# A change to a kernel

A Trainium2 kernel in Tile for eight cores. Each change is traced through the code before it is run; then its result is given, and at the end why.

## The inputs

From the reference program:

~~~python
kernel_name = 'mk_audio_tower_d1_tok_audfeat512_r4_e307fc'
~~~

The reference program's inputs, by name, type and shape, before any split over the cores:

~~~text
x: bfloat16 [128, 256, 128]
L0_tok_ln_gamma: bfloat16 [128]
L0_tok_ln_beta: bfloat16 [128]
L0_tok_W: bfloat16 [512, 128]
L0_tok_b: bfloat16 [128]
L0_attn_Wq: bfloat16 [128, 128]
L0_attn_Wk: bfloat16 [128, 128]
L0_attn_Wv: bfloat16 [128, 128]
L0_attn_Wb: bfloat16 [8, 128]
L0_attn_mixing: bfloat16 [8, 128]
L0_attn_Wd: bfloat16 [128, 128]
L0_attn_bd: bfloat16 [128]
L0_ffn_w_gating: bfloat16 [128, 6]
L0_ffn_gamma: bfloat16 [128]
L0_ffn_w1: bfloat16 [6, 128, 512]
L0_ffn_w2: bfloat16 [6, 512, 128]
~~~

## The kernel

This version passes the check below.

~~~python
import numpy as np
import concourse.bass as bass
from concourse import mybir
FP = mybir.dt.float32
BF = mybir.dt.bfloat16
HF = mybir.dt.float16
I32 = mybir.dt.int32
ACT = mybir.ActivationFunctionType
OP = mybir.AluOpType
AX = mybir.AxisListType
P = "L0_"
NT, TG = 8, 2
G = NT // TG
TK = TG * 128
H, DH, E, HC = 8, 16, 6, 4
QD = 5
NEWTON1 = (1, 2, 3)
NEWTON = (0, 1)
NEWTON2 = (2, 3)
MD = 4
def input_shard_spec():
    return {"x": (("core_a", "core_b", "hbm"), None, None)}
def _bf(a):
    import ml_dtypes
    return np.ascontiguousarray(a).astype(ml_dtypes.bfloat16)
def _constants():
    a = np.zeros((128, 256), np.float32)
    a[:, 0:128] = np.eye(128)
    a[:, 128:256] = np.eye(128) - 1.0 / 128
    b = np.zeros((128, 256 + 16 + 512 + 12), np.float32)
    for b2 in range(2):
        for t in range(2):
            for k in range(16):
                row = b2 * 32 + t * 16 + k
                b[row, t * 128 + b2 * 64 : t * 128 + b2 * 64 + 64] = 1.0
                b[row, 256 + k] = 1.0
    for h in range(8):
        b[h, 272 + h * 64 : 272 + h * 64 + 64] = 1.0
    b[:, 784:796] = np.tile(np.arange(8, 2, -1), 2)
    return _bf(a), _bf(b)
def kernel(tc, ins, outs):
    nc = tc.nc
    x = ins["x"]
    out = outs[0]
    groups = [list(range(8))]
    ca, cb_ = _constants()
    d_a = nc.inline_tensor(ca, name="c_a")
    d_b = nc.inline_tensor(cb_, name="c_b")
    V, S, T, GP = nc.vector, nc.scalar, nc.tensor, nc.gpsimd
    with (
        tc.sbuf_pool(name="const", bufs=1) as cp,
        tc.sbuf_pool(name="work", bufs=3) as wp,
        tc.sbuf_pool(name="keep", bufs=4) as kp,
        tc.psum_pool(name="psa", bufs=1) as psa,
        tc.psum_pool(name="pss", bufs=2) as pst,
        tc.psum_pool(name="psm", bufs=2) as psm,
        tc.psum_pool(name="psc", bufs=1) as psc,
        tc.psum_pool(name="psy", bufs=2) as psy,
    ):
        with tc.block(schedule_with_timeline_sim=True):
            xs = cp.tile([128, NT, 512], BF, name="xs")
            xv = x.rearrange("b (s four) e -> (b s) (four e)", four=4).rearrange("(t p) f -> p t f", p=128)
            cA = cp.tile([128, 256], BF, name="cA")
            cB = cp.tile([128, 796], BF, name="cB")
            wtok = cp.tile([128, 4, 128], BF, name="wtok")
            wnat = cp.tile([128, 4, 128], BF, name="wnat")
            nat = cp.tile([19, 128], BF, name="nat")
            rows = cp.tile([1, 2, 128], BF, name="rows")
            wg = cp.tile([128, 6], BF, name="wg")
            w1 = cp.tile([128, E, 512], BF, name="w1")
            w2 = cp.tile([128, HC, E, 128], BF, name="w2")
            nc.scalar.dma_start(cA[:], d_a[:, :])
            nc.sync.dma_start(xs[:, 0:2, :], xv[:, 0:2, :])
            nc.scalar.dma_start(wtok[:], ins[P + "tok_W"].rearrange("(j e) d -> e j d", j=4))
            for i, (n, k) in enumerate((("tok_ln_gamma", 1), ("tok_ln_beta", 1), ("ffn_gamma", 1))):
                GP.dma_start(nat[16 + i : 17 + i, :], ins[P + n].rearrange("(o e) -> o e", o=1))
            GP.dma_start(nat[0:8, :], ins[P + "attn_mixing"][:, :])
            GP.dma_start(nat[8:16, :], ins[P + "attn_Wb"][:, :])
            nc.sync.dma_start(xs[:, 2:4, :], xv[:, 2:4, :])
            GP.dma_start(rows[:, 0, :], ins[P + "tok_b"].rearrange("(o e) -> o e", o=1))
            GP.dma_start(rows[:, 1, :], ins[P + "attn_bd"].rearrange("(o e) -> o e", o=1))
            nc.sync.dma_start(xs[:, 4:8, :], xv[:, 4:8, :])
            for i, n in enumerate(["Wq", "Wk", "Wv", "Wd"]):
                nc.sync.dma_start(wnat[:, i, :], ins[P + "attn_" + n][:, :])
            nc.sync.dma_start(cB[:], d_b[:, :])
            nc.sync.dma_start(wg[:], ins[P + "ffn_w_gating"][:, :])
            nc.sync.dma_start(w1[:], ins[P + "ffn_w1"].rearrange("e d h -> d e h"))
            for c in range(HC):
                nc.sync.dma_start(
                    w2[:, c], ins[P + "ffn_w2"].rearrange("e (c p) d -> c p e d", p=128)[c]
                )
            identb = cA[:, 0:128]
            cenb = cA[:, 128:256]
            sel = cB[:, 0:256].rearrange("p (t s) -> p t s", t=2)
            m16 = cB[0:64, 256:272]
            dh1 = cB[:, 272:784]
            tie = cB[:, 784:796].rearrange("p (t e) -> p t e", t=2)
            phases = {}
            def phase(k, inst):
                phases.setdefault(k, []).append(inst)
            LNEXP, EXP, GELU = "natural_log_exp_and_others", "exp_and_others", "gelu_and_others"
            phase(("p", 0), S.preload_act_table_set(LNEXP))
            ones = cp.tile([128, 128], BF, name="ones")
            GP.memset(ones[:], 0.0)
            GP.memset(ones[0:1, :], 1.0)
            brow = cp.tile([128, 128], HF, name="brow")
            bdrow = cp.tile([128, 128], BF, name="bdrow")
            cbTs = cp.tile([128, G, TK], BF, name="cbTs")
            nms = cp.tile([128, 2, 16, 32], BF, name="nms")
            for z_ in (brow, bdrow):
                GP.memset(z_[:], 0.0)
            V.memset(cbTs[:].rearrange("p g t -> p (g t)").bitcast(FP), 0.0)
            V.memset(nms[:].rearrange("p a c l -> p (a c l)").bitcast(FP), 0.0)
            ident = cp.tile([128, 128], HF, name="ident")
            V.tensor_copy(ident[:], identb)
            cen = cp.tile([128, 128], HF, name="cen")
            V.tensor_copy(cen[:], cenb)
            wide = cp.tile([128, 2, 192], HF, name="wide")
            GP.memset(wide[:], 0.0)
            GP.tensor_copy(wide[:, :, 64:128], identb.rearrange("p (m u) -> p u m", u=2))
            def shift(t, u):
                return wide[:, u, 64 - 64 * t : 192 - 64 * t]
            epst = cp.tile([128, 3], FP, name="epst")
            GP.memset(epst[:, 2:3], 1e-6)
            GP.memset(epst[:, 0:1], 1e-5)
            GP.memset(epst[:, 1:2], 1e-10)
            pw = psm.tile([128, 1024], BF, name="pw", tag="m")
            T.transpose(pw[:, 0:19], nat[:], identb[0:19, 0:19])
            col = cp.tile([128, 20], FP, name="col")
            V.tensor_copy(col[:, 0:19], pw[:, 0:19])
            colb = cp.tile([128, 20], BF, name="colb")
            V.tensor_copy(colb[:, 0:19], pw[:, 0:19])
            mixT, gam, fgam = col[:, 0:8], col[:, 16:17], col[:, 18:19]
            wtg = cp.tile([128, 4, 128], HF, name="wtg")
            V.tensor_scalar(wtg[:], wtok[:], gam, None, OP.mult)
            pc = psc.tile([128, 512], FP, name="pc", tag="c")
            T.matmul(pc[:], cen[:], wtg[:].rearrange("p j d -> p (j d)"), start=True, stop=True)
            wtc = cp.tile([128, 4, 128], HF, name="wtc")
            S.copy(wtc[:].rearrange("p j d -> p (j d)"), pc[:])
            pb = pst.tile([128, 512], FP, name="pb", tag="s")
            for j in range(4):
                T.matmul(pb[0:1, 0:128], colb[:, 17:18], wtok[:, j, :], start=(j == 0), stop=(j == 3))
            V.tensor_tensor(brow[0:1, :], pb[0:1, 0:128], rows[:, 0, :], OP.add)
            GP.tensor_copy(bdrow[0:1, :], rows[:, 1, :])
            def rsqrt(ve, n, tag):
                y = wp.tile([128, n], FP, name="y", tag=tag + "y")
                V.tensor_scalar(y[:].bitcast(I32), ve.bitcast(I32), -0.5, float(0x5F375A86), OP.mult, OP.add)
                a = wp.tile([128, n], FP, name="a", tag=tag + "a")
                for _ in range(2):
                    V.tensor_tensor(a[:], y[:], y[:], OP.mult)
                    V.scalar_tensor_tensor(a[:], a[:], -0.5, ve, OP.mult, OP.mult)
                    V.scalar_tensor_tensor(y[:], a[:], 1.5, y[:], OP.add, OP.mult)
                return y
            wT = cp.tile([128, 4, 128], BF, name="wT")
            wc = cp.tile([128, 392], HF, name="wc")
            def prepare():
                pv = psy.tile([128, 512], BF, name="pv", tag="y")
                for i in range(4):
                    T.transpose(pv[:, i * 128 : (i + 1) * 128], wnat[:, i, :], identb)
                S.copy(wT[:].rearrange("p i d -> p (i d)"), pv[:])
                pq = psy.tile([128, 512], FP, name="pq", tag="y")
                T.matmul(pq[:, 0:384], cenb, wT[:, 0:3, :].rearrange("p i d -> p (i d)"), start=True, stop=True)
                T.matmul(pq[:, 384:392], cenb, colb[:, 8:16], start=True, stop=True)
                S.copy(wc[:], pq[:, 0:392])
                yield
            hs, xTs, atts, h2s, fTs = {}, {}, {}, {}, {}
            A, C, M, SC, Y = (psa, "a"), (psc, "c"), (psm, "m"), (pst, "s"), (psy, "y")
            STAGE1 = (A, C, Y, Y)
            STAGE4 = (C, A, SC, M)
            def stage1(g):
                n = TG * 4
                st = wp.tile([128, n, 6], FP, name="st")
                for t in range(TG):
                    for j in range(4):
                        V.bn_stats(st[:, t * 4 + j, :], xs[:, g * TG + t, j * 128 : (j + 1) * 128])
                q = wp.tile([128, n], FP, name="q")
                dm = wp.tile([128, n], FP, name="dm")
                V.tensor_tensor(dm[:], st[:, :, 1], st[:, :, 4], OP.subtract)
                if g not in NEWTON1:
                    V.tensor_tensor(q[:], st[:, :, 2], st[:, :, 5], OP.add)
                    V.scalar_tensor_tensor(dm[:], dm[:], 32.0, dm[:], OP.mult, OP.mult)
                    V.tensor_tensor(q[:], q[:], dm[:], OP.add)
                    r = wp.tile([128, n], FP, name="r")
                    phase(("t", g), S.activation(r[:], q[:], ACT.Ln, scale=1.0 / 128, bias=epst[:, 2:3]))
                    phase(("t", g), S.activation(r[:], r[:], ACT.Exp, scale=-0.5))
                else:
                    V.scalar_tensor_tensor(q[:], st[:, :, 2], 128 * 1e-6, st[:, :, 5], OP.add, OP.add)
                    V.scalar_tensor_tensor(dm[:], dm[:], 0.25, dm[:], OP.mult, OP.mult)
                    V.scalar_tensor_tensor(q[:], q[:], 1.0 / 128, dm[:], OP.mult, OP.add)
                    r = rsqrt(q[:], n, "tk")
                yield
                xr = wp.tile([128, TG, 4, 128], HF, name="xr")
                for t in range(TG):
                    if g < 1 and t == 1:
                        for j in range(4):
                            V.tensor_scalar(xr[:, t, j, :], xs[:, g * TG + t, j * 128 : (j + 1) * 128],
                                            r[:, t * 4 + j : t * 4 + j + 1], None, OP.mult)
                        continue
                    GP.tensor_tensor(
                        xr[:, t], xs[:, g * TG + t, :].rearrange("p (j e) -> p j e", j=4),
                        r[:, t * 4 : t * 4 + 4].unsqueeze(2).broadcast_to([128, 4, 128]), OP.mult,
                    )
                yield
                pool, tag = STAGE1[g]
                pt = pool.tile([128, 1024], HF, name="pt", tag=tag)
                for t in range(TG):
                    for j in range(4):
                        k = t * 4 + j
                        T.transpose(pt[:, k * 128 : (k + 1) * 128], xr[:, t, j, :], ident[:])
                xnT = wp.tile([128, 1024], HF, name="xnT")
                if g < 2:
                    for t in range(TG):
                        S.copy(xnT[:, t * 512 : (t + 1) * 512], pt[:, t * 512 : (t + 1) * 512])
                else:
                    S.copy(xnT[:], pt[:])
                yield
                hps = pool.tile([128, 512], FP, name="hps", tag=tag)
                for t in range(TG):
                    ht = hps[:, t * 128 : (t + 1) * 128]
                    for j in range(4):
                        k = t * 4 + j
                        T.matmul(ht, xnT[:, k * 128 : (k + 1) * 128], wtc[:, j, :], start=(j == 0), stop=False)
                    T.matmul(ht, ones[:], brow[:], start=False, stop=True)
                h = kp.tile([128, TG, 128], FP, name="h")
                phase(("s", g), S.activation(h[:].rearrange("p t d -> p (t d)"), hps[:, 0:TK], ACT.Gelu))
                hs[g] = h
            def transposed(o, name, pool, tag):
                pt1 = pool.tile([128, 1024], HF, name="pt1", tag=tag)
                for t in range(TG):
                    T.transpose(pt1[:, t * 128 : (t + 1) * 128], o[:, t, :], ident[:])
                oT = wp.tile([128, TK], HF, name=name)
                S.copy(oT[:], pt1[:, 0:TK])
                return oT
            def aggregate(src, tag):
                st = wp.tile([128, TG, 6], FP, name="st1", tag=tag + "st")
                mv = wp.tile([128, TG, 2], FP, name="mv", tag=tag + "mv")
                for t in range(TG):
                    V.bn_stats(st[:, t, :], src[:, t, :])
                    V.bn_aggr(mv[:, t, :], st[:, t, :])
                return mv
            def stage2(g):
                h = hs[g]
                mv = aggregate(h, "l1")
                if g in NEWTON:
                    ve = wp.tile([128, TG], FP, name="ve1")
                    V.tensor_scalar(ve[:], mv[:, :, 1], 1e-5, None, OP.add)
                    r = rsqrt(ve[:], TG, "l1")
                else:
                    ln = wp.tile([128, TG], FP, name="ln1")
                    phase(("r", g), S.activation(ln[:], mv[:, :, 1], ACT.Ln, bias=epst[:, 0:1]))
                    r = wp.tile([128, TG], FP, name="r1")
                    phase(("r", g), S.activation(r[:], ln[:], ACT.Exp, scale=-0.5))
                o = wp.tile([128, TG, 128], HF, name="x1")
                GP.tensor_tensor(o[:], h[:], r[:].unsqueeze(2).broadcast_to([128, TG, 128]), OP.mult)
                xT = transposed(o, "xT", psa, "a")
                yield
                qkp = psa.tile([128, 512], FP, name="qkp", tag="a")
                T.matmul(qkp[:, 0:TK], wc[:, 0:128], xT[:], start=True, stop=True)
                T.matmul(qkp[:, TK : 2 * TK], wc[:, 128:256], xT[:], start=True, stop=True)
                qkT = wp.tile([128, 2, TK], BF, name="qkT")
                S.copy(qkT[:].rearrange("p a t -> p (a t)"), qkp[:])
                yield
                vps = psa.tile([128, 512], FP, name="vps", tag="a")
                for t in range(TG):
                    T.matmul(vps[:, t * 128 : (t + 1) * 128], xT[:, t * 128 : (t + 1) * 128], wc[:, 256:384],
                             start=True, stop=True)
                T.matmul(vps[0:8, TK : 2 * TK], wc[:, 384:392], xT[:], start=True, stop=True)
                yield
                vx = wp.tile([128, TG, H, DH + 1], BF, name="vx")
                GP.memset(vx[:, :, :, DH : DH + 1], 1.0)
                S.copy(vx[:, :, :, 0:DH], vps[:, 0:TK].rearrange("p (t h d) -> p t h d", t=TG, h=H))
                cbT = cbTs[:, g, :]
                S.copy(cbT[0:8, :], vps[0:8, TK : 2 * TK])
                qh = wp.tile([128, H, TK], BF, name="qh")
                GP.tensor_tensor(
                    qh[:, QD:H, :], qkT[:, 0, :].unsqueeze(1).broadcast_to([128, H - QD, TK]),
                    mixT[:, QD:H].unsqueeze(2).broadcast_to([128, H - QD, TK]), OP.mult,
                )
                for hh in range(QD):
                    V.tensor_scalar(qh[:, hh, :], qkT[:, 0, :], mixT[:, hh : hh + 1], None, OP.mult)
                atts[g] = (qkT, vx, cbT, qh)
            def stage3(g):
                qkT, vx, cbT, qh = atts[g]
                sps = []
                m1 = wp.tile([128, TG * 16], BF, name="mx1")
                for t in range(TG):
                    sp = (psy if g % 2 else pst).tile([128, 512], FP, name="sp", tag="y" if g % 2 else "s")
                    T.matmul(sp[:], cbT[:, t * 128 : (t + 1) * 128], dh1, start=True, stop=True, skip_group_check=True)
                    for b2 in range(2):
                        c0 = t * 128 + b2 * 64
                        T.matmul(sp[b2 * 64 : b2 * 64 + 64, :], qkT[:, 1, c0 : c0 + 64], qh[:, :, c0 : c0 + 64],
                                 start=False, stop=True, skip_group_check=True)
                    V.tensor_reduce(m1[:, t * 16 : (t + 1) * 16], sp[:].rearrange("p (c l) -> p c l", l=32), AX.X, OP.max,
                                    apply_transpose=True)
                    sps.append(sp)
                yield
                mps = psm.tile([128, 1024], BF, name="mps", tag="m")
                T.transpose(mps[0:32, 0:128], m1[:], identb)
                neg = wp.tile([64, 32], BF, name="neg")
                for b2 in range(2):
                    V.tensor_reduce(
                        neg[b2 * 32 : b2 * 32 + 32, :],
                        mps[0:32, b2 * 64 : b2 * 64 + 64].rearrange("p (s l) -> p l s", s=2),
                        AX.X, OP.max, negate=True,
                    )
                nm = nms[:, g % 2]
                GP.tensor_tensor(
                    nm[0:64], m16.unsqueeze(2).broadcast_to([64, 16, 32]),
                    neg[:].unsqueeze(1).broadcast_to([64, 16, 32]), OP.mult,
                )
                yield
                cx = psm.tile([128, TG, H, DH + 1], FP, name="cx", tag="m")
                for t in range(TG):
                    sp = sps[t]
                    T.matmul(sp[:], sel[:, t, :], nm.rearrange("p c l -> p (c l)"),
                             start=False, stop=True, skip_group_check=True)
                    pT = wp.tile([128, H, 64], BF, name="pT")
                    phase(("a", g), S.activation(pT[:].rearrange("p h l -> p (h l)"), sp[:], ACT.Exp, scale=0.25))
                    for hh in range(H):
                        for b2 in range(2):
                            b = slice(b2 * 64, b2 * 64 + 64)
                            T.matmul(cx[b, t, hh, :], pT[b, hh, :], vx[b, t, hh, :], start=True, stop=True)
                yield
                rc = wp.tile([128, TG, H], FP, name="rc")
                V.reciprocal(rc[:], cx[:, :, :, DH])
                ctx = kp.tile([128, TG, 128], HF, name="ctx")
                V.tensor_tensor(
                    ctx[:].rearrange("p t (h d) -> p (t h) d", h=H),
                    cx[:].rearrange("p t h d -> p (t h) d")[:, :, 0:DH],
                    rc[:].rearrange("p t h -> p (t h)").unsqueeze(2).broadcast_to([128, TG * H, DH]), OP.mult,
                )
                h2s[g] = ctx
            def stage4(g):
                ctx, h = h2s[g], hs[g]
                pool, tag = STAGE4[g]
                cT = transposed(ctx, "cT", pool, tag)
                yield
                ops = pool.tile([128, 512], FP, name="ops", tag=tag)
                for t in range(TG):
                    ot = ops[:, t * 128 : (t + 1) * 128]
                    T.matmul(ot, cT[:, t * 128 : (t + 1) * 128], wT[:, 3, :], start=True, stop=False)
                    T.matmul(ot, ones[:], bdrow[:], start=False, stop=True)
                h2 = kp.tile([128, TG, 128], FP, name="h2")
                V.tensor_tensor(
                    h2[:].rearrange("p t d -> p (t d)"), ops[:, 0:TK], h[:].rearrange("p t d -> p (t d)"), OP.add
                )
                mv = aggregate(h2, "l2")
                h2h = wp.tile([128, TG, 128], HF, name="h2h")
                GP.tensor_copy(h2h[:], h2[:])
                if g in NEWTON2:
                    ve = wp.tile([128, 2, TG], FP, name="ve2")
                    V.tensor_scalar(ve[:, 0, :], mv[:, :, 1], 1.0 + 1e-5, 1e-10, OP.mult, OP.add)
                    V.tensor_scalar(ve[:, 1, :], mv[:, :, 1], 1e-5, None, OP.add)
                    rr = rsqrt(ve[:].rearrange("p a t -> p (a t)"), 2 * TG, "l2")
                else:
                    ln = wp.tile([128, 2, TG], FP, name="ln2")
                    phase(("g", g), S.activation(ln[:, 0, :], mv[:, :, 1], ACT.Ln, scale=1.0 + 1e-5, bias=epst[:, 1:2]))
                    rr = wp.tile([128, TG], FP, name="rr")
                    phase(("g", g), S.activation(rr[:], ln[:, 0, :], ACT.Exp, scale=-0.5))
                    phase(("g", g), S.activation(ln[:, 1, :], mv[:, :, 1], ACT.Ln, bias=epst[:, 0:1]))
                o = wp.tile([128, TG, 128], HF, name="x2")
                for t in range(TG):
                    V.tensor_scalar(o[:, t, :], h2[:, t, :], mv[:, t, 0:1], rr[:, t : t + 1], OP.subtract, OP.mult)
                yield
                pt2 = pool.tile([128, 1024], HF, name="pt2", tag=tag)
                for t in range(TG):
                    T.transpose(pt2[:, t * 128 : (t + 1) * 128], o[:, t, :], ident[:])
                pq2 = pt2[:, 0:TK].rearrange("p (q u) -> p u q", u=2)
                fT = wp.tile([128, TK], HF, name="fT")
                S.copy(fT[:].rearrange("p (u q) -> p u q", u=2), pq2)
                fg = wp.tile([128, TK], HF, name="fg")
                S.activation(fg[:].rearrange("p (u q) -> p u q", u=2), pq2, ACT.Copy, scale=fgam)
                rt = wp.tile([128, TG], FP, name="rt")
                rth = wp.tile([128, TG], HF, name="rth")
                if g in NEWTON2:
                    V.tensor_tensor(rt[:], ve[:, 0, :], rr[:, 0:TG], OP.mult)
                    V.tensor_tensor(rth[:], rt[:], rr[:, TG : 2 * TG], OP.mult)
                else:
                    V.tensor_tensor(rt[:], ln[:, 0, :], ln[:, 1, :], OP.subtract)
                    phase(("g", g), S.activation(rth[:], rt[:], ACT.Exp, scale=0.5))
                yield
                lps = pool.tile([128, 512], FP, name="lps", tag=tag)
                for u in range(2):
                    T.matmul(lps[:, u * 6 : u * 6 + 6], fT[:, u * 128 : (u + 1) * 128], wg[:], start=True, stop=True)
                for u in range(2):
                    for t in range(TG):
                        T.matmul(lps[:, 16 + u : 17 + u], shift(t, u), rth[:, t : t + 1], start=(t == 0), stop=(t == TG - 1))
                lv = lps[:, 0 : TG * 6].rearrange("p (t e) -> p t e", t=TG)
                def bc(a):
                    return a.unsqueeze(2).broadcast_to([128, TG, 6])
                l1 = wp.tile([128, TG], FP, name="gl1")
                V.tensor_reduce(l1[:], lv, AX.X, OP.max)
                mk = wp.tile([128, TG, 6], FP, name="mk")
                for t in range(TG):
                    V.scalar_tensor_tensor(mk[:, t, :], lv[:, t, :], l1[:, t : t + 1], tie[:, t, :], OP.is_ge, OP.mult)
                kx = wp.tile([128, TG], BF, name="kx")
                V.tensor_reduce(kx[:], mk[:], AX.X, OP.max)
                yield
                kps = pool.tile([128, 512], FP, name="kps", tag=tag)
                for t in range(TG):
                    T.matmul(kps[:, t * 128 : (t + 1) * 128], kx[:, t : t + 1].broadcast_to([128, 128]), identb,
                             start=True, stop=True)
                kb = wp.tile([128, TK], HF, name="kb")
                S.copy(kb[:], kps[:, 0:TK])
                mb = wp.tile([128, E, TK], HF, name="mb")
                xm = wp.tile([128, E, TK], HF, name="xm")
                for e in reversed(range(E)):
                    V.tensor_scalar(mb[:, e, :], kb[:], float(8 - e), None, OP.is_equal)
                for eng, e0, e1 in ((GP, MD, E), (V, 0, MD)):
                    eng.tensor_tensor(
                        xm[:, e0:e1, :], mb[:, e0:e1, :], fg[:].unsqueeze(1).broadcast_to([128, e1 - e0, TK]), OP.mult
                    )
                yield
                lg = wp.tile([128, TG, 6], FP, name="lg")
                V.tensor_tensor(lg[:], lv, bc(l1[:]), OP.subtract)
                V.tensor_tensor(lg[:], lg[:], bc(lps[:, 16:18]), OP.mult)
                eg = wp.tile([128, TG, 6], FP, name="eg")
                phase(("e", g), S.activation(lg[:], lg[:], ACT.Tanh, scale=0.5))
                V.tensor_scalar(eg[:], lg[:], -1.0, 1.0, OP.mult, OP.add)
                V.reciprocal(eg[:], eg[:])
                V.scalar_tensor_tensor(eg[:], lg[:], 1.0, eg[:], OP.add, OP.mult)
                V.tensor_tensor(mk[:], tie, bc(kx[:]), OP.is_equal)
                z = wp.tile([128, TG], FP, name="z")
                V.tensor_reduce(z[:], eg[:], AX.X, OP.add)
                V.scalar_tensor_tensor(eg[:], mk[:], 0.5, eg[:], OP.is_lt, OP.mult)
                s2 = wp.tile([128, TG], FP, name="s2")
                V.tensor_reduce(s2[:], eg[:], AX.X, OP.max)
                V.scalar_tensor_tensor(z[:], z[:], 1e-9, s2[:], OP.mult, OP.add)
                V.tensor_scalar(z[:], z[:], 1.0, None, OP.add)
                gt = wp.tile([128, TG], FP, name="gt")
                V.reciprocal(gt[:], z[:])
                cg = wp.tile([128, TG, 6], FP, name="cg")
                V.tensor_tensor(cg[:], mk[:], bc(gt[:]), OP.mult)
                dg = wp.tile([128, TG, E, 128], HF, name="dg")
                for t in range(TG):
                    GP.tensor_tensor(
                        dg[:, t], ident[:].unsqueeze(1).broadcast_to([128, E, 128]),
                        cg[:, t, :].unsqueeze(2).broadcast_to([128, E, 128]), OP.mult,
                    )
                fTs[g] = (xm, dg, h2h)
            def stage5(g):
                xm, dg, h2h = fTs[g]
                hid = wp.tile([128, HC, TK], BF, name="hid")
                for c2 in range(HC // 2):
                    ph = psy.tile([128, 512], FP, name="ph", tag="y")
                    for ci in range(2):
                        c = c2 * 2 + ci
                        for e in range(E):
                            T.matmul(ph[:, ci * TK : (ci + 1) * TK], w1[:, e, c * 128 : (c + 1) * 128], xm[:, e, :],
                                     start=(e == 0), stop=(e == E - 1))
                    yield
                    phase(("f", g), S.activation(hid[:, c2 * 2 : c2 * 2 + 2, :].rearrange("p c t -> p (c t)"), ph[:], ACT.Gelu))
                ysb = wp.tile([128, TG, E, 128], HF, name="ysb")
                for t in range(TG):
                    for eh in range(2):
                        yp = psy.tile([128, 384], FP, name="yp", tag="y")
                        for c in range(HC):
                            T.matmul(yp[:], hid[:, c, t * 128 : (t + 1) * 128],
                                     w2[:, c, eh * 3 : eh * 3 + 3, :].rearrange("p e d -> p (e d)"),
                                     start=(c == 0), stop=(c == HC - 1))
                        yield
                        S.copy(ysb[:, t, eh * 3 : eh * 3 + 3, :].rearrange("p e d -> p (e d)"), yp[:])
                fin = psy.tile([128, 512], FP, name="fin", tag="y")
                for u in range(2):
                    dst = fin[:, u * 128 : u * 128 + 128]
                    for t in range(TG):
                        T.matmul(dst, shift(t, u), h2h[:, t, :], start=(t == 0), stop=False)
                    for e in range(E):
                        T.matmul(dst, dg[:, u, e, :], ysb[:, u, e, :], start=False, stop=(e == E - 1))
                yield
                ob = wp.tile([128, 256], BF, name="ob")
                S.copy(ob[:], fin[:, 0:256])
                every = wp.tile([128, 8, TK], BF, name="every")
                with tc.collective(replica_groups=groups, shared_outs=[every[:]], sems=1) as cc:
                    (recv,) = cc.sems
                    cc.remote_dma_broadcast_einops(
                        every[:], ob[:], remote_sem=recv, repeat="R p f -> S p R f"
                    )
                    cc.wait_inc(recv, 16, acquire=[every[:]])
                ov = out.rearrange("b s d -> (b s) d").rearrange("(r g p u) d -> g p r (u d)", r=8, g=G, u=2)[g]
                nc.sync.dma_start(ov, every[:])
            def chain(*gens):
                for x_ in gens:
                    yield from x_
            def pre(k, table):
                phase(("p", k), S.preload_act_table_set(table))
                yield
            def weave(*gens):
                live = list(gens)
                while live:
                    for x_ in list(live):
                        try:
                            next(x_)
                        except StopIteration:
                            live.remove(x_)
            def run(*gens):
                for x_ in gens:
                    for _ in x_:
                        pass
            run(stage1(0), pre(1, GELU), prepare(), stage1(1), stage2(0), stage3(0))
            run(stage1(2), stage2(1), stage1(3), pre(2, LNEXP), stage3(1), stage2(2))
            run(stage4(0), stage3(2), stage2(3), stage3(3), stage4(1), stage4(2), stage4(3))
            run(pre(3, GELU), stage5(0), stage5(1), stage5(2), stage5(3))
            order = [
                ["p0", "t0"],
                ["p1", "s0", "s1", "s2", "s3"],
                ["p2", "a0", "a1", "a2", "a3", "r2", "r3", "g0", "g1"],
                ["p3", "e0", "e1", "f0", "e2", "f1", "e3", "f2", "f3"],
            ]
            info = mybir.DependencyInfo(mybir.DependencyClass.NoSync, mybir.DependencyReason.DATA)
            prev = []
            for names in order:
                steps = [[n] for n in names if n[0] == "p"] + [[n for n in names if n[0] != "p"]]
                for step in steps:
                    cur = [i_ for n in step for i_ in phases[(n[0], int(n[1:]))]]
                    for c in cur:
                        for p_ in prev:
                            tc.add_manual_dep(c.ins, p_.ins.name, info, reason="table")
                    prev = cur
~~~

## The check

Each version is built for the chip and then run in the instruction-level simulator with its race detector on. The run must end, and the outputs must be finite and agree with the reference within bounds. A version can fail by a data race, a semaphore race, a deadlock, NaN or inf, wrong values, a read of memory that it has not written, or a refusal by the build. The simulator fills memory that was never written with NaN and refuses most reads of bytes that still belong to an earlier tile. Tile gives a tile its slot at its first write; tiles of one tag take their slots in the order in which the code first writes them, while other ready work may be reordered; a deadlock over slots is found when the kernel is built. The race detector takes semaphore waits and drains, with what follows from them, as order. Queue order serves between TensorE's matmuls and transposes, except in the row-tile case below; on another engine it does not order a compute instruction's write after an earlier compute instruction's read, whatever the distance. It also counts as data races, when nothing orders them, two engines on one PSUM bank and 32-partition quadrant, reads included; two matmuls from different row tiles of one tiling mode into one bank and quadrant; and two Pool instructions in which different Q7 cores both read or both write the same 16 partitions, the cores being counted from each operand's start partition. A wait on an engine's compute instruction covers its earlier compute instructions. Most reads of SBUF or PSUM bytes last written under another tensor's name are refused, padding included.

## Change 1, to the kernel above

~~~diff
--- before.py
+++ after.py
@@ -498,14 +498,16 @@
                     for _ in x_:
                         pass
             run(stage1(0), pre(1, GELU), prepare(), stage1(1), stage2(0), stage3(0))
-            run(stage1(2), stage2(1), stage1(3), pre(2, LNEXP), stage3(1), stage2(2))
-            run(stage4(0), stage3(2), stage2(3), stage3(3), stage4(1), stage4(2), stage4(3))
-            run(pre(3, GELU), stage5(0), stage5(1), stage5(2), stage5(3))
+            run(stage2(1), stage1(2), stage4(0), stage1(3), pre(2, LNEXP), stage3(1), stage2(2))
+            run(stage3(2), stage2(3), pre(3, GELU), pre(4, LNEXP), stage3(3), stage4(1), stage4(2), stage4(3))
+            run(stage5(0), pre(5, GELU), stage5(1), stage5(2), stage5(3))
             order = [
                 ["p0", "t0"],
                 ["p1", "s0", "s1", "s2", "s3"],
-                ["p2", "a0", "a1", "a2", "a3", "r2", "r3", "g0", "g1"],
-                ["p3", "e0", "e1", "f0", "e2", "f1", "e3", "f2", "f3"],
+                ["p2", "a0", "a1", "r2", "r3", "g0", "a2"],
+                ["p3", "e0", "f0"],
+                ["p4", "a3", "g1"],
+                ["p5", "e1", "e2", "f1", "e3", "f2", "f3"],
             ]
             info = mybir.DependencyInfo(mybir.DependencyClass.NoSync, mybir.DependencyReason.DATA)
             prev = []
~~~

### Trace

1. The diff, in order.
 - Second `run`: `stage2(1)` moves ahead of `stage1(2)`, and `stage4(0)` enters before `stage1(3)`. Tags a, y, c and the `wp`/`kp` tags are affected.
 - Third `run`: `stage4(0)` leaves; `pre(3, GELU), pre(4, LNEXP)` enter between `stage2(3)` and `stage3(3)`. PSUM tags a, s, y, m; tag c leaves this `run` with `stage4(0)`.
 - Fourth `run`: `pre(3, GELU)` leaves, and `pre(5, GELU)` follows `stage5(0)`. Tag y.
 - `order`: six groups replace four. `e0`, `f0` come under p3; `a3`, `g1` under p4; the rest under p5. No shape, index or semaphore changes.

2. Are all phase keys present? `phases[(n[0], int(n[1:]))]` needs p0 to p5: p0 is made at the top, p1 to p5 by `pre`. t0, s0–s3, a0–a3, r2, r3, g0, g1, e0–e3 and f0–f3 all occur, since NEWTON1 leaves only t0, NEWTON leaves r2 and r3, and NEWTON2 leaves g0 and g1. No KeyError.

3. Is the right table active for each group? p2 loads LNEXP for Exp (a), Ln/Exp (r, g). p3 loads GELU for Tanh (`e0`) and Gelu (`f0`), as those phases had before. p4 is LNEXP for `a3`, `g1`; p5 is GELU. The Trainium skill's ScalarE page says a function missing from the active set writes garbage with no fault, but that this is normally prevented by a load put before every activation that needs one, so the ordering matters for the number of table loads; the groups match their functions.

4. Tag a, one slot: stage1(0) pt, hps; stage2(0) pt1, qkp, vps; then stage2(1), stage2(2), stage2(3), stage4(1). That sequence is the same as before the diff, and each tile's readers depend on nothing later in tag a.

5. Tag c, one slot: pc, stage1(1), then stage4(0) pt1, ops, pt2, lps, kps. Does kps block on lps? The last reads of lps are `V.tensor_tensor(lg[:], lg[:], bc(lps[:, 16:18]), OP.mult)` and the one above it. Both come after kps in the code, but neither depends on kps or on `e0`; ready work may be reordered, so they run first and free the slot. pt2's readers wait for `rr`, from g0, which needs p2, which needs s0–s3. Does s2 or s3 need tag c? STAGE1 gives g = 2 and 3 tag y, so no circle there.

6. Tag m, two slots: pw, then mps and cx for g = 0 to 3, then stage4(3). For g = 0 to 2, cx needs a0, a1, a2, all in the p2 group. This closes.

7. Tag y, two slots, in code order:
 - pv, pq from prepare;
 - pt, hps of stage1(2); pt, hps of stage1(3);
 - two sp of stage3(1), from `(psy if g % 2 else pst)`;
 - two sp of stage3(3);
 - ph, ph, four yp, fin of stage5(0).
 stage3(1)'s two sp are released after a1, which is in the p2 group and needs only p2. The two sp of stage3(3) then take both slots.

8. When do stage3(3)'s sp tiles leave? Their last reader is `S.activation(pT[:]..., sp[:], ACT.Exp, scale=0.25)`, recorded as phase a3. One activation per t, so each of the two tiles is held until its own a3 instruction.

9. What must precede a3? The loop adds `tc.add_manual_dep(c.ins, p_.ins.name, ...)` for every c in `cur` and p_ in `prev`. With `["p3", "e0", "f0"]` followed by `["p4", "a3", "g1"]`, the steps are [p3], [e0, f0], [p4], [a3, g1]. So p4 waits for both f0 Gelus, and both a3 Exps wait for p4.

10. What must precede f0? Each f0 reads `ph = psy.tile([128, 512], FP, name="ph", tag="y")`, filled by the w1 matmuls. ph's first write follows both sp of g = 3 in code order, and first writes within a tag keep that order. With bufs=2 and both slots held, the first ph needs an sp released, hence an a3.

11. The circle: a3 → p4 → f0 → ph → slot of sp(3) → a3. Can reordering escape it? Letting ph take a slot before sp(3) would break the tag order. Before the diff, a3 sat in the p2 group and f0 in the p3 group, so sp(3) left first and ph followed; the old order had no such circle.

12. Remaining place: `e0` is traced in stage4(0) before a1, r2, r3 and a2, yet waits for p3. The old order likewise had `e0` traced before p3. Only `eg`, `cg`, `dg` and their like wait with it, and those tags are used by stage4 alone; no second circle is needed.

13. Weighing: the circle of step 11 is certain on every schedule and is met while slots are being allocated, before any simulated data could go wrong. Forecast: the build finds a deadlock over tag y.

Verdict before the run: it deadlocks (chance of passing: 3 in 100).

### Result

The version deadlocked.

~~~text
concourse.bass_interp.DeadlockException: Deadlock detected!
Tile ph_1194 (needed by I-1195, InstMatmult from kernel.py::449) is waiting for a slot of tag 'y' of pool 'psy' (bufs=2); all of that tag's slots are held by sp_847, sp_852.
If the tiles on a line above must be live at the same time, raise bufs= for their tag or give some of them another tag.
Core 0, ins I-845, InstLoadActFuncSet from kernel.py::486 deadlocked waiting for instruction I-1207, InstActivation from kernel.py::452 to start in instruction I-845
Core 0, ins I-845, InstLoadActFuncSet from kernel.py::486 deadlocked waiting for instruction I-1221, InstActivation from kernel.py::452 to start in instruction I-845
Core 0, ins I-866, InstActivation from kernel.py::318 deadlocked waiting for instruction I-845, InstLoadActFuncSet from kernel.py::486 to start in instruction I-866
Core 0, ins I-867, InstMatmult from kernel.py::322 deadlocked waiting for instruction I-866, InstActivation from kernel.py::318 to complete in instruction I-867
Core 0, ins I-868, InstMatmult from kernel.py::322 deadlocked waiting for instruction I-866, InstActivation from kernel.py::318 to complete in instruction I-868
Core 0, ins I-868, InstMatmult from kernel.py::322 deadlocked waiting for instruction I-867, InstMatmult from kernel.py::322 to start in instruction I-868
Core 0, ins I-869, InstMatmult from kernel.py::322 deadlocked waiting for instruction I-867, InstMatmult from kernel.py::322 to start in instruction I-869
Core 0, ins I-870, InstMatmult from kernel.py::322 deadlocked waiting for instruction I-866, InstActivati
~~~

## Trying a fix

Step 11's circle is the message's: ph_1194 waits while sp_847 and sp_852 hold both slots of psy tag y, and table load I-845 waits for the Gelus I-1207 and I-1221. stage5(0) has to be traced before stage3(3), so that its y tiles precede sp.

~~~diff
--- before.py
+++ after.py
@@ -500,6 +500,6 @@
             run(stage1(0), pre(1, GELU), prepare(), stage1(1), stage2(0), stage3(0))
             run(stage2(1), stage1(2), stage4(0), stage1(3), pre(2, LNEXP), stage3(1), stage2(2))
-            run(stage3(2), stage2(3), pre(3, GELU), pre(4, LNEXP), stage3(3), stage4(1), stage4(2), stage4(3))
-            run(stage5(0), pre(5, GELU), stage5(1), stage5(2), stage5(3))
+            run(stage3(2), stage2(3), pre(3, GELU), stage5(0), pre(4, LNEXP), stage3(3), stage4(1), stage4(2), stage4(3))
+            run(pre(5, GELU), stage5(1), stage5(2), stage5(3))
             order = [
                 ["p0", "t0"],
~~~

Tag y now runs sp of g = 1, then two ph, four yp and fin of stage5(0), then sp of g = 3. The seven tiles need only e0 and f0, which wait for p3 and not for a3. stage4(0) is traced earlier, so xm, dg and h2h exist. No tile or byte is added. The remaining risk is a race or a slot order that the deadlock hid, perhaps around the earlier broadcast. Chance of passing: 85 in 100.

The patched version passed the check.

The run confirms that the build no longer finds a deadlock and that the check passes; the patched version was not run on a chip. The patch cures the fault for the check and keeps all six phase groups. The scores of `stage3(3)` now wait for slots of tag y that tiles of `stage5(0)` release. The cause's "has to be traced before stage3(3)" is too strong: putting those `sp` under tag s, whose earlier tiles are released without any phase after the p2 group, would by the same rule also break this circle.

## Why change 1 failed

The deciding rule, that tiles of one tag are first written in code order, is stated with the check. Manual edges that hold the last readers of earlier tiles behind the reader of a later tile of the same tag therefore close a circle once those held tiles fill all its slots. In the first kernel a3 stood in the p2 group, before f0 in the p3 group, so both slots were freed first.

On a chip. The build stops while the instructions are being ordered, so no program exists and nothing reaches a chip.

The trace in hindsight. The forecast was right, and by the true cause. Steps 8 to 11 decided it. Step 4 holds where it says of tag a "That sequence is the same as before the diff": earlier `stage1(2)` preceded `stage2(1)`, but neither order changes tag a itself, since STAGE1[2] is Y. The doubt of step 5, `kps` behind `lps` on tag c, is not named in the printed part of the message, and the patched version, which keeps `stage4(0)` on C, passes. Step 12 is wrong where it says of `eg`, `cg`, `dg` and their like that "those tags are used by stage4 alone": `stage5` reads `dg` in the matmuls into `fin`, so with three slots the `dg` of g = 3 waits for those matmuls of g = 0. This closes no circle of its own, and the patched version passes with it.

To carry over. When manual ordering edges put one phase after another, check whether the later phase's instructions release pool slots that the earlier phase's tiles, written later under the same tag, must take.
